# Extending the four-bank expert pipeline of the last pair back into the second half of the pair before it, across the vector, tensor and scalar engines

A Trainium2 kernel in raw Bass, reviewed for correctness before it was run.

## The reference

~~~python
import numpy as np
import jax
import jax.numpy as jnp
def _softmax(x, axis=-1):
    return jax.nn.softmax(x, axis=axis)
def _gelu(x):
    return jax.nn.gelu(x, approximate=True)
def _silu(x):
    return jax.nn.silu(x)
def _sigmoid(x):
    return jax.nn.sigmoid(x)
def _layernorm(x, axis=-1, eps=1e-05):
    m = jnp.mean(x, axis=axis, keepdims=True)
    v = jnp.var(x, axis=axis, keepdims=True)
    return (x - m) / jnp.sqrt(v + eps)
def _scatter_add(tgt, idx, src, axis=0):
    return tgt.at[idx].add(src)
def _segment_sum(src, seg, n):
    return jax.ops.segment_sum(src, seg, n)
kernel_name = 'mk_adaln_attn_ffn_d1_seqx_r8_04c0f9'
def setup_inputs(seed: int=0):
    np.random.seed(seed)
    _w = jnp.asarray
    def _rec_inputs():
        import jax
        import jax.numpy as jnp
        _rk = jax.random.key(seed)
        x = -0.0003929 + 0.9999 * jax.random.normal(jax.random.fold_in(_rk, 1), (8, 128, 128), jnp.float32)
        _lenS = 128 - jax.random.randint(jax.random.fold_in(_rk, 7), (8,), 0, max(1, 128 // 4) + 1, jnp.int32)
        _lenS2 = 128 - jax.random.randint(jax.random.fold_in(_rk, 8), (8,), 0, max(1, 128 // 4) + 1, jnp.int32)
        itok_B_0_63 = jax.random.randint(jax.random.fold_in(_rk, 11), (8,), 0, 64, jnp.int32)
        condB_zX = jax.random.uniform(jax.random.fold_in(_rk, 12), (8,), jnp.float32, 0.0, 0.983423)
        condB_zY = jax.random.uniform(jax.random.fold_in(_rk, 13), (8,), jnp.float32, 0.0, 0.979075)
        condB_zR = jax.random.uniform(jax.random.fold_in(_rk, 14), (8,), jnp.float32, 0.0, 0.9968)
        return (x, itok_B_0_63, condB_zX, condB_zY, condB_zR)
    x, itok_B_0_63, condB_zX, condB_zY, condB_zR = _rec_inputs()
    def _L0_cond_setup():
        import jax, jax.numpy as jnp
        import numpy as np
        NUM_CATEGORIES = 64
        INPUT_DIM = 128
        HIDDEN_DIM = 128
        B = 32
        S = 64
        key = jax.random.key(seed)
        kx, kc, kw = jax.random.split(key, 3)
        x = jax.random.normal(kx, (B, S, INPUT_DIM), dtype=jnp.float32)
        cat_ids = jax.random.randint(kc, (B,), 0, NUM_CATEGORIES, dtype=jnp.int32)
        W = 0.02 * jax.random.normal(kw, (NUM_CATEGORIES, INPUT_DIM, HIDDEN_DIM), dtype=jnp.float32)
        b = jnp.zeros((NUM_CATEGORIES, HIDDEN_DIM), dtype=jnp.float32)
        return {'x': x, 'cat_ids': cat_ids, 'W': W, 'b': b}
    _L0_cond_all = _L0_cond_setup()
    _L0_cond_in = {k: v for k, v in _L0_cond_all.items() if k in ('W', 'b')}
    del _L0_cond_all
    def _L0_attn_setup():
        import jax, jax.numpy as jnp
        import numpy as np
        import math
        D_MODEL = 128
        N_HEADS = 16
        D_HEAD = D_MODEL // N_HEADS
        LSR_RANK = 32
        B, T = (4, 256)
        key = jax.random.key(seed)
        ks = jax.random.split(key, 11)
        s = 1.0 / math.sqrt(D_MODEL)
        x = jax.random.normal(ks[0], (B, T, D_MODEL), dtype=jnp.float32)
        Wq = jax.random.uniform(ks[1], (D_MODEL, D_MODEL), minval=-s, maxval=s)
        bq = jax.random.uniform(ks[2], (D_MODEL,), minval=-s, maxval=s)
        Wk = jax.random.uniform(ks[3], (D_MODEL, D_MODEL), minval=-s, maxval=s)
        bk = jax.random.uniform(ks[4], (D_MODEL,), minval=-s, maxval=s)
        Wv = jax.random.uniform(ks[5], (D_MODEL, D_MODEL), minval=-s, maxval=s)
        bv = jax.random.uniform(ks[6], (D_MODEL,), minval=-s, maxval=s)
        Wo = jax.random.uniform(ks[7], (D_MODEL, D_MODEL), minval=-s, maxval=s)
        bo = jax.random.uniform(ks[8], (D_MODEL,), minval=-s, maxval=s)
        Wq_lsr = jax.random.normal(ks[9], (N_HEADS, D_HEAD, LSR_RANK)) / math.sqrt(D_HEAD)
        Wk_lsr = jax.random.normal(ks[10], (N_HEADS, D_HEAD, LSR_RANK)) / math.sqrt(D_HEAD)
        return {'x': x, 'Wq': Wq, 'bq': bq, 'Wk': Wk, 'bk': bk, 'Wv': Wv, 'bv': bv, 'Wo': Wo, 'bo': bo, 'Wq_lsr': Wq_lsr, 'Wk_lsr': Wk_lsr}
    _L0_attn_all = _L0_attn_setup()
    _L0_attn_in = {k: v for k, v in _L0_attn_all.items() if k in ('Wq', 'bq', 'Wk', 'bk', 'Wv', 'bv', 'Wo', 'bo', 'Wq_lsr', 'Wk_lsr')}
    del _L0_attn_all
    def _L0_cond2_setup():
        import jax, jax.numpy as jnp
        import numpy as np
        key = jax.random.key(seed)
        k1, k2, k3, k4 = jax.random.split(key, 4)
        B, H, W = (64, 128, 128)
        return {'y': jax.random.uniform(k1, (B, H, W), dtype=jnp.float32), 'zX': jax.random.uniform(k2, (B, 1), dtype=jnp.float32), 'zY': jax.random.uniform(k3, (B, 1), dtype=jnp.float32), 'zR': jax.random.uniform(k4, (B, 1), dtype=jnp.float32), 'dx': 1, 'dy': 1}
    _L0_cond2_all = _L0_cond2_setup()
    _L0_cond2_in = {k: v for k, v in _L0_cond2_all.items() if k in ()}
    del _L0_cond2_all
    def _L0_ffn_setup():
        import jax, jax.numpy as jnp
        import numpy as np
        E = 8
        TOP_K = 2
        D = 128
        H = 2 * D
        key = jax.random.key(seed)
        k0, k1, k2, k3, k4 = jax.random.split(key, 5)
        scale = 0.02
        x = jax.random.normal(k0, (4, 256, D), dtype=jnp.float32)
        Wg = jax.random.normal(k1, (D, E), dtype=jnp.float32) * scale
        W1 = jax.random.normal(k2, (E, D, H), dtype=jnp.float32) * scale
        W2 = jax.random.normal(k3, (E, D, H), dtype=jnp.float32) * scale
        W3 = jax.random.normal(k4, (E, H, D), dtype=jnp.float32) * scale
        return {'x': x, 'Wg': Wg, 'W1': W1, 'W2': W2, 'W3': W3}
    _L0_ffn_all = _L0_ffn_setup()
    _L0_ffn_in = {k: v for k, v in _L0_ffn_all.items() if k in ('Wg', 'W1', 'W2', 'W3')}
    del _L0_ffn_all
    return {'x': x, 'itok_B_0_63': itok_B_0_63, 'condB_zX': condB_zX, 'condB_zY': condB_zY, 'condB_zR': condB_zR, 'L0_cond_W': _L0_cond_in['W'], 'L0_cond_b': _L0_cond_in['b'], 'L0_attn_Wq': _L0_attn_in['Wq'], 'L0_attn_bq': _L0_attn_in['bq'], 'L0_attn_Wk': _L0_attn_in['Wk'], 'L0_attn_bk': _L0_attn_in['bk'], 'L0_attn_Wv': _L0_attn_in['Wv'], 'L0_attn_bv': _L0_attn_in['bv'], 'L0_attn_Wo': _L0_attn_in['Wo'], 'L0_attn_bo': _L0_attn_in['bo'], 'L0_attn_Wq_lsr': _L0_attn_in['Wq_lsr'], 'L0_attn_Wk_lsr': _L0_attn_in['Wk_lsr'], 'L0_ffn_Wg': _L0_ffn_in['Wg'], 'L0_ffn_W1': _L0_ffn_in['W1'], 'L0_ffn_W2': _L0_ffn_in['W2'], 'L0_ffn_W3': _L0_ffn_in['W3']}
def reference(x, itok_B_0_63, condB_zX, condB_zY, condB_zR, L0_cond_W, L0_cond_b, L0_attn_Wq, L0_attn_bq, L0_attn_Wk, L0_attn_bk, L0_attn_Wv, L0_attn_bv, L0_attn_Wo, L0_attn_bo, L0_attn_Wq_lsr, L0_attn_Wk_lsr, L0_ffn_Wg, L0_ffn_W1, L0_ffn_W2, L0_ffn_W3):
    import jax
    import jax.numpy as jnp
    def _L0_cond_ref(x, cat_ids, W, b):
        import jax, jax.numpy as jnp
        import numpy as np
        NUM_CATEGORIES = 64
        INPUT_DIM = 128
        HIDDEN_DIM = 128
        B = 32
        S = 64
        selected_W = W[cat_ids]
        selected_b = b[cat_ids]
        out = jnp.einsum('bsd,bdh->bsh', x, selected_W) + selected_b[:, None, :]
        return out
    def _L0_attn_ref(x, Wq, bq, Wk, bk, Wv, bv, Wo, bo, Wq_lsr, Wk_lsr):
        import jax, jax.numpy as jnp
        import numpy as np
        import math
        D_MODEL = 128
        N_HEADS = 16
        D_HEAD = D_MODEL // N_HEADS
        LSR_RANK = 32
        B, T = (4, 256)
        Bq, Tq, _ = x.shape
        def split_heads(y):
            return y.reshape(Bq, Tq, N_HEADS, D_HEAD).transpose(0, 2, 1, 3)
        q = split_heads(x @ Wq.T + bq)
        k = split_heads(x @ Wk.T + bk)
        v = split_heads(x @ Wv.T + bv)
        q_lr = jnp.einsum('bhtd,hdr->bhtr', q, Wq_lsr)
        k_lr = jnp.einsum('bhtd,hdr->bhtr', k, Wk_lsr)
        scale = 1.0 / math.sqrt(max(LSR_RANK, 1))
        scores = jnp.einsum('bhir,bhjr->bhij', q_lr, k_lr) * scale
        causal_mask = jnp.triu(jnp.ones((Tq, Tq), dtype=bool), k=1)
        scores = jnp.where(causal_mask, jnp.float32(-jnp.inf), scores)
        attn = jax.nn.softmax(scores, axis=-1)
        y = jnp.einsum('bhij,bhjd->bhid', attn, v)
        y = y.transpose(0, 2, 1, 3).reshape(Bq, Tq, D_MODEL)
        return y @ Wo.T + bo
    def _L0_cond2_ref(y, zX, zY, zR, dx, dy):
        import jax, jax.numpy as jnp
        import numpy as np
        yp_x = jnp.pad(y, ((0, 0), (0, 0), (1, 1)), mode='reflect')
        lap_x = (yp_x[:, :, :-2] - 2.0 * y + yp_x[:, :, 2:]) / (dx * dx)
        yp_y = jnp.pad(y, ((0, 0), (1, 1), (0, 0)), mode='reflect')
        lap_y = (yp_y[:, :-2, :] - 2.0 * y + yp_y[:, 2:, :]) / (dy * dy)
        du_dt = zX[:, :, None] * lap_x + zY[:, :, None] * lap_y + zR[:, :, None] * y * (1.0 - y)
        return du_dt
    def _L0_ffn_ref(x, Wg, W1, W2, W3):
        import jax, jax.numpy as jnp
        import numpy as np
        E = 8
        TOP_K = 2
        D = 128
        H = 2 * D
        logits = jnp.einsum('bsd,de->bse', x, Wg)
        top_vals, top_idx = jax.lax.top_k(logits, TOP_K)
        probs = jax.nn.softmax(top_vals, axis=-1)
        onehot = jax.nn.one_hot(top_idx, E, dtype=x.dtype)
        weights = jnp.einsum('bsk,bske->bse', probs, onehot)
        out = jnp.zeros_like(x)
        for e in range(E):
            u = jnp.einsum('bsd,dh->bsh', x, W1[e])
            v = jnp.einsum('bsd,dh->bsh', x, W2[e])
            h = u * jax.nn.sigmoid(u) * v
            y = jnp.einsum('bsh,hd->bsd', h, W3[e])
            out = out + y * weights[..., e][..., None]
        return out
    x = x + _L0_attn_ref(_L0_cond_ref(x, itok_B_0_63, L0_cond_W, L0_cond_b), L0_attn_Wq, L0_attn_bq, L0_attn_Wk, L0_attn_bk, L0_attn_Wv, L0_attn_bv, L0_attn_Wo, L0_attn_bo, L0_attn_Wq_lsr, L0_attn_Wk_lsr)
    x = x + _L0_ffn_ref(_L0_cond2_ref(x, condB_zX[:, None], condB_zY[:, None], condB_zR[:, None], 1, 1), L0_ffn_Wg, L0_ffn_W1, L0_ffn_W2, L0_ffn_W3)
    return x
_drawn_inputs = setup_inputs
def setup_inputs(seed=0):
    import zlib
    import numpy as np
    out = dict(_drawn_inputs(seed))
    spreads = {'L0_cond_b': (0.0, 0.1)}
    factors = {'condB_zX': 2.922,
     'condB_zY': 4.148,
     'L0_cond_W': 3.619,
     'L0_attn_Wq': 8.0,
     'L0_attn_bq': 8.0,
     'L0_attn_Wk': 8.0,
     'L0_attn_bk': 8.0,
     'L0_attn_Wq_lsr': 8.0,
     'L0_attn_Wk_lsr': 8.0}
    for name, (base, spread) in spreads.items():
        noise = np.random.default_rng([zlib.crc32(name.encode()), seed]).standard_normal(out[name].shape)
        drawn = base * np.exp(spread * noise) if base else spread * noise
        out[name] = jnp.asarray(drawn.astype(out[name].dtype))
    for name, factor in factors.items():
        out[name] = (out[name] * factor).astype(out[name].dtype)
    return out
~~~

## The kernel before

This version passed the check below.

Parts that the change does not touch are left out, as marked.

~~~python
import concourse.bass as bass
from concourse import mybir
from contextlib import ExitStack
def adaln_attention_reaction_moe(
    nc: bass.Bass,
    x: bass.AP,
    category: bass.AP,
    coef_x: bass.AP,
    coef_y: bass.AP,
    coef_r: bass.AP,
    cond_w: bass.AP,
    cond_b: bass.AP,
    wq: bass.AP,
    bq: bass.AP,
    wk: bass.AP,
    bk: bass.AP,
    wv: bass.AP,
    bv: bass.AP,
    wo: bass.AP,
    bo: bass.AP,
    wq_lsr: bass.AP,
    wk_lsr: bass.AP,
# ... lines 23 to 27 left out
):
# ... lines 29 to 33 left out
    ALU = mybir.AluOpType
    ACT = mybir.ActivationFunctionType
    AX = mybir.AxisListType.X
    B, T, D = x.shape
    CATS = cond_w.shape[0]
    H, DH, RANK = wq_lsr.shape
    E, _, HID = w1.shape
    PAIRS = B // 2
    HALF = B // 2
    QR = 4
    QC = H // QR
    SLOTS = 2 * E
    GROUPS = 2 * QR
    PARTS = 3
    STACK = PARTS * PARTS * DH
    SCALE = float(RANK) ** -0.5
    MASKED = -1e30
    assert D == T == H * DH == 128 and HID == 256 and B == 8 and QC == 4
    ctx = ExitStack()
    with ctx:
        def sb(name, shape, dt=F32):
            return ctx.enter_context(nc.sbuf_tensor(name, shape, dt))
        def pb(name):
            return ctx.enter_context(nc.psum_tensor(name, [128, 512], F32))
        def sem(name):
            return ctx.enter_context(nc.semaphore(name))
        def stack_of(p, i):
            return stack[:, i, :, :] if p == 1 else stack_kept[:, p - 2, i, :, :]
        def group_at(f, s, ahead):
            n = (s + 9) // 2
            if s % 2 == 0 or (n >= GROUPS and not ahead):
                return None
            return (f + 1, n) if n < GROUPS else (f + 2, n - GROUPS)
        def tail_bank(p, s):
            if isinstance(p, int) and p == 0 and s < SLOTS - 1:
                return ps_y[s % 2][:, 0:2 * T]
            return ps_s[(s // 2 + s % 2 + 1) % 2][:, 0:2 * T]
        def uv_bank(f, s):
            ring = ps_uv + [ps_t, ps_m] if isinstance(f, int) and f == PAIRS - 1 else ps_uv
            return ring[s % len(ring)]
        def hidden_of(f, s):
            ring = [hidden[:, 0, :, :], hidden[:, 1, :, :]]
            if isinstance(f, int) and f == PAIRS - 1:
                ring += [y_nat[:, :, :], yT[:, :, :]]
            return ring[s % len(ring)]
        def silu_of(f, s):
            ring = [silu_u[:, 0, :], silu_u[:, 1, :]]
            if isinstance(f, int) and f == PAIRS - 1:
                ring.append(du_part[:, :, :].rearrange("h b t -> h (b t)"))
            return ring[s % len(ring)]
        def q_bank(half):
            return ps_uv[0] if half else ps_y[0]
        def k_bank(half):
            return ps_uv[1] if half else ps_y[1]
        def later(p):
            return not isinstance(p, int) or p > 0
        x_nat = sb("x_nat", [T, B, D])
        cond_w_sb = sb("cond_w_sb", [D, B, D])
        cond_b_sb = sb("cond_b_sb", [CATS, D])
        proj_w = sb("proj_w", [128, 3, D])
        wk_nat = sb("wk_nat", [128, D])
        lsr_nat = sb("lsr_nat", [128, 2, RANK])
        cols_in = sb("cols_in", [128, 3])
        bo_rows = sb("bo_rows", [T, D])
        cat_row = sb("cat_row", [1, B], I32)
        cat_i = sb("cat_i", [CATS, B], I32)
        coef_rows = sb("coef_rows", [T, 3, B])
        w_gate_sb = sb("w_gate_sb", [D, E])
        w12_nat = sb("w12_nat", [D, 2, E, HID])
        w3_sb = sb("w3_sb", [128, E, 2, D])
        ident = sb("ident", [128, 128])
        ident_b = sb("ident_b", [128, 128], BF16)
        causal_b = sb("causal_b", [T, QC, T], BF16)
        head_rows = sb("head_rows", [128, H])
        stencil = sb("stencil", [T, T])
        part_i = sb("part_i", [CATS, 1], I32)
        part_f = sb("part_f", [CATS, 1])
        expert_i = sb("expert_i", [T, 4, E], I32)
# ... lines 112 to 127 left out
        qk_rest = sb("qk_rest", [128, 2, 2 * T])
        k_head = sb("k_head", [128, 2, QR, QC, T])
        stack_kept = sb("stack_kept", [STACK, PAIRS - 2, 2, H, 2 * T], BF16)
        v_all = sb("v_all", [T, PAIRS, 2, D])
# ... lines 132 to 140 left out
        yT_raw = sb("yT_raw", [128, 2, T])
        y_nat = sb("y_nat", [T, 2, D])
        yT = sb("yT", [128, 2, T])
        x1 = sb("x1", [T, 2, D + 2])
        side_sum = sb("side_sum", [T, 2, D])
        react = sb("react", [T, 2, D])
        react_x = sb("react_x", [T, 2, D])
        du_part = sb("du_part", [T, 2, D])
        du = sb("du", [T, 2, D])
        duT = sb("duT", [D, 2, T])
# ... lines 151 to 162 left out
        tanh_u = sb("tanh_u", [128, 2, 2 * T])
        silu_u = sb("silu_u", [128, 2, 2 * T])
        hidden = sb("hidden", [128, 2, 2, T])
        acc = sb("acc", [T, 2, D])
        result = sb("result", [T, 2, D])
        q_trip = nc.dram_tensor("q_trip", [PAIRS, PARTS, DH, H, 2 * T], BF16).ap()
        k_trip = nc.dram_tensor("k_trip", [PAIRS, 2 * PARTS - 1, DH, H, 2 * T], BF16).ap()
        ps_uv = [pb("ps_uv0"), pb("ps_uv1")]
        ps_s = [pb("ps_s0"), pb("ps_s1")]
        ps_t = pb("ps_t")
        ps_y = [pb("ps_y0"), pb("ps_y1")]
        ps_m = pb("ps_m")
        in_x = [sem("in_x0"), sem("in_x1")]
        in_cat = sem("in_cat")
# ... lines 177 to 269 left out
        silu_done = sem("silu_done")
        hid_done = sem("hid_done")
        y_done = sem("y_done")
        acc_done = sem("acc_done")
# ... lines 274 to 276 left out
        def _(sp):
# ... lines 278 to 282 left out
            def through_dram(p):
                for a in range(PARTS):
                    sp.wait_ge(part_cp[a], p)
                    sp.dma_start(q_trip[p, a].rearrange("d h t -> h d t"), qk_parts[:, p, a, 0, :])\
                      .then_inc(q_out[p], 16)
                    for row in ([a, a + PARTS] if a < PARTS - 1 else [a]):
                        sp.dma_start(k_trip[p, row].rearrange("d h t -> h d t"), qk_parts[:, p, a, 1, :])\
                          .then_inc(k_out[p], 16)
# ... lines 291 to 329 left out
        def _(pool):
# ... lines 331 to 381 left out
            def diffusion_terms(p):
                pool.wait_ge(x1_edges, p + 1)
                pool.tensor_tensor(side_sum[:, :, :], x1[:, :, 0:D], x1[:, :, 2:D + 2], ALU.add)\
                    .then_inc(side_done, 1)
                if not later(p):
                    return
                for b in range(2):
                    last = pool.tensor_scalar(react[:, b, :], x1[:, b, 1:D + 1], coef_p[:, 2, b:b + 1],
# ... lines 390 to 429 left out
            place_gates(0)
            def body(f, ahead):
                if ahead:
                    for b in range(2):
                        stage_values(f + 2, b)
# ... lines 435 to 440 left out
        def _(act):
# ... lines 442 to 446 left out
            def exps(p, g):
                G = GROUPS * p + g
                act.wait_ge(max_done, G + 1)
                if g >= 2 or later(p):
                    act.wait_ge(pT_done, G - 1)
                if g % QR == 0 and later(p):
                    act.wait_ge(inv_done, 2 * p - 1 + g // QR)
                for c in range(QC):
                    last = nc.scalar.activation(probs[:, g % 2, c, :], ps_s[g % 2][:, T * c:T * c + T], ACT.Exp,
                                                bias=neg_max[:, g % 2, c:c + 1],
                                                accum_out=row_sum[:, g // QR, c, g % QR:g % QR + 1])
                last.then_inc(exp_done, 1)
            def copy_probsT(p, g):
                G = GROUPS * p + g
                act.wait_ge(pT_done, G + 1)
                if g >= 2 or later(p):
                    act.wait_ge(av_done, G - 1)
                nc.scalar.activation(probsT[:, g % 2, :, :], ps_t[:, :].rearrange("j (c i) -> j c i", c=QC), ACT.Copy)\
                    .then_inc(pT_cp, 1)
            def copy_yT(p):
                act.wait_ge(yT_mm, p + 1)
                nc.scalar.activation(yT[:, :, :], tail_bank(p, 10).rearrange("h (b i) -> h b i", b=2), ACT.Identity,
                                     bias=cols_in[:, 2:3]).then_inc(yT_cp, 1)
            def copy_duT(p):
                act.wait_ge(duT_mm, p + 1)
                nc.scalar.activation(duT[:, :, :], tail_bank(p, 14).rearrange("d (b s) -> d b s", b=2), ACT.Copy)\
                    .then_inc(duT_cp, 1)
            def tanh_slot(f, s):
                act.wait_ge(uv_done, SLOTS * f + s + 1)
                if s >= 2:
                    act.wait_ge(silu_done, SLOTS * f + s - 1)
                nc.scalar.activation(tanh_u[:, s % 2, :], uv_bank(f, s)[:, 0:2 * T], ACT.Tanh, scale=0.5)\
                    .then_inc(tanh_done, 1)
            def tanh_gap(f):
                act.wait_ge(gap_done, f + 1)
                nc.scalar.activation(gap_t[:, :], gap[:, :], ACT.Tanh, scale=0.5).then_inc(gap_tanh, 1)
            def copy_xT(half):
                act.wait_ge(xT_mm, half + 1)
                if half:
                    act.wait_ge(hT_mm, half)
                nc.scalar.activation(xT[:, :, :],
                                     ps_uv[0][:, :].rearrange("d (b t) -> d b t", b=HALF), ACT.Copy).then_inc(xT_cp, 1)
            def copy_q(half):
                act.wait_ge(q_mm, half + 1)
                nc.scalar.activation(qk_all[:, 2 * half:2 * half + 2, 0, :],
                                     q_bank(half)[:, :].rearrange("h (p t) -> h p t", p=2), ACT.Identity,
                                     bias=cols_in[:, 1:2]).then_inc(q_cp, 1)
            def copy_v(half):
                act.wait_ge(v_mm, half + 1)
                nc.scalar.activation(v_all[:, 2 * half:2 * half + 2, :, :],
                                     ps_uv[0][:, :].rearrange("t (p b h) -> t p b h", p=2, b=2), ACT.Copy)\
                    .then_inc(v_cp, 1)
            def first_part(p):
                act.wait_ge(q_cp, p // 2 + 1)
                act.wait_ge(k_cp, p // 2 + 1)
                nc.scalar.activation(qk_parts[:, p, 0, :, :], qk_all[:, p, :, :], ACT.Copy).then_inc(part_cp[0], 1)
            def second_part(p):
                act.wait_ge(rest_done, p)
# ... lines 505 to 547 left out
            copy_probsT(1, 3)
            def body(f, ahead):
                for s in range(SLOTS):
                    if s == 11:
                        copy_yT(f + 1)
# ... lines 553 to 555 left out
                    if s == 1:
                        tanh_gap(f)
                    if group_at(f, s - 1, ahead):
                        exps(*group_at(f, s - 1, ahead))
                    if group_at(f, s - 2, ahead):
                        copy_probsT(*group_at(f, s - 2, ahead))
            with act.Fori(0, PAIRS - 2) as f:
                body(f, True)
            body(PAIRS - 2, False)
            for s in range(SLOTS):
                tanh_slot(PAIRS - 1, s)
                if s == 1:
                    tanh_gap(PAIRS - 1)
        @block.vector
        def _(dve):
# ... lines 571 to 574 left out
            def copy_probsT(p, g):
                G = GROUPS * p + g
                dve.wait_ge(pT_done, G + 1)
                if g >= 2 or later(p):
                    dve.wait_ge(av_done, G - 1)
                nc.vector.tensor_copy(probsT[:, g % 2, :, :], ps_t[:, :].rearrange("j (c i) -> j c i", c=QC))\
                    .then_inc(pT_cp, 1)
            def stage_first_values():
# ... lines 583 to 587 left out
            def mask_keys(r):
                for c in range(QC):
                    h = QR * c + r
                    last = nc.vector.tensor_scalar(k_head[:, :, r, c, :],
                                                   qk_all[:, 0, 1, :].rearrange("k (b t) -> k b t", b=2),
                                                   head_rows[:, h:h + 1], None, ALU.mult)
                last.then_inc(k_masked, 1)
            def copy_yraw(p):
                dve.wait_ge(av_done, GROUPS * p + GROUPS)
                nc.vector.tensor_copy(yT_raw[:, :, :], ps_m[:, 0:2 * T].rearrange("h (b i) -> h b i", b=2))\
                    .then_inc(yraw_cp, 1)
            def invert_sums(p, b):
# ... lines 600 to 602 left out
            def norm_y(p):
                dve.wait_ge(ytr_done, p + 1)
                dve.wait_ge(inv_done, 2 * p + 2)
                nc.vector.tensor_tensor(
                    y_nat[:, :, :].rearrange("i b (h d) -> i (b h) d", h=H),
                    tail_bank(p, 9).rearrange("i (n d) -> i n d", d=DH),
                    inv_sum[:, :].rearrange("i (n a) -> i n a", a=1).to_broadcast([T, 2 * H, DH]),
                    ALU.mult).then_inc(ynorm_done, 1)
            def copy_yT(p):
                dve.wait_ge(yT_mm, p + 1)
                nc.vector.tensor_scalar(yT[:, :, :].rearrange("h b i -> h (b i)"), tail_bank(p, 10),
                                        cols_in[:, 2:3], None, ALU.add).then_inc(yT_cp, 1)
            def copy_duT(p):
# ... lines 616 to 638 left out
            def diffuse(p):
                dve.wait_ge(side_done, p + 1)
                dve.wait_ge(rx_done, p + 1)
                for b in range(2):
                    nc.vector.scalar_tensor_tensor(du_part[:, b, :], side_sum[:, b, :], coef_p[:, 0, b:b + 1],
                                                   react_x[:, b, :], ALU.mult, ALU.add).then_inc(dup_done, 1)
                dve.wait_ge(lap_done, p + 1)
                for b in range(2):
                    dve.wait_ge(dup_done, 2 * p + b + 1)
                    last = nc.vector.scalar_tensor_tensor(du[:, b, :], tail_bank(p, 13)[:, D * b:D * b + D],
                                                          coef_p[:, 1, b:b + 1], du_part[:, b, :],
                                                          ALU.mult, ALU.add)
                last.then_inc(du_done, 1)
            def split_duT(p):
                if later(p):
                    dve.wait_ge(uv_done, SLOTS * p)
                dve.wait_ge(duT_cp, p + 1)
                flat = duT[:, :, :].rearrange("d b t -> d (b t)")
                nc.vector.tensor_copy(duT_hi[:, :], flat).then_inc(duh_cp, 1)
                dve.wait_ge(duh_cp, p + 1)
                nc.vector.tensor_tensor(duT_lo[:, :], flat, duT_hi[:, :].bitcast(F32), ALU.subtract)\
                    .then_inc(dul_cp, 1)
            def rank_experts(f):
                dve.wait_ge(lg_mm, f + 1)
                nc.vector.tensor_copy(logits[:, :, :], tail_bank(f, 15)[:, 0:2 * E].rearrange("t (b e) -> t b e", b=2))
                for b in range(2):
                    last = nc.vector.max(top8[:, b, :], tail_bank(f, 15)[:, E * b:E * b + E])
                last.then_inc(top_done, 1)
                dve.wait_ge(top_done, f + 1)
                nc.vector.tensor_tensor(gap[:, :].rearrange("t (b a) -> t b a", a=1), top8[:, :, 0:1],
                                        top8[:, :, 1:2], ALU.subtract).then_inc(gap_done, 1)
                for b in range(2):
                    last = nc.vector.max_index(top_i[:, b, :], top8[:, b, :], logits[:, b, :])
                last.then_inc(index_done, 1)
                dve.wait_ge(index_done, f + 1)
                nc.vector.tensor_copy(top_f[:, :, :], top_i[:, :, 0:2]).then_inc(index_f, 1)
            def weigh_experts(f):
                dve.wait_ge(index_f, f + 1)
                nc.vector.tensor_tensor(same[:, :, :], expert_f[:, :, :],
                                        top_f[:, :, :].rearrange("t b (k a) -> t (b k) a", a=1)
                                        .to_broadcast([T, 4, E]), ALU.is_equal).then_inc(compared, 1)
                dve.wait_ge(gap_tanh, f + 1)
                for k, sign in enumerate((0.25, -0.25)):
                    nc.vector.tensor_scalar(gate2[:, :, k:k + 1], gap_t[:, :].rearrange("t (b a) -> t b a", a=1),
                                            sign, 0.25, ALU.mult, ALU.add).then_inc(gate2_done, 1)
            def silu(f, s):
                dve.wait_ge(tanh_done, SLOTS * f + s + 1)
                if isinstance(f, int) and f == PAIRS - 1 and s >= 3:
                    dve.wait_ge(hid_done, SLOTS * f + s - 2)
                nc.vector.scalar_tensor_tensor(silu_of(f, s), tanh_u[:, s % 2, :], 1.0,
                                               uv_bank(f, s)[:, 0:2 * T], ALU.add, ALU.mult).then_inc(silu_done, 1)
            def gate_hidden(f, s):
                dve.wait_ge(silu_done, SLOTS * f + s + 1)
                if isinstance(f, int) and f == PAIRS - 1 and s >= 4:
                    dve.wait_ge(y_done, SLOTS * f + s - 3)
                nc.vector.tensor_tensor(hidden_of(f, s).rearrange("h b t -> h (b t)"), silu_of(f, s),
                                        uv_bank(f, s)[:, 2 * T:4 * T], ALU.mult).then_inc(hid_done, 1)
            def add_expert(f, e):
                dve.wait_ge(y_done, SLOTS * f + 2 * e + 2)
                if e == 0:
                    dve.wait_ge(gates_done, f + 1)
                else:
                    dve.wait_ge(acc_done, E * f + e)
                if e == E - 1:
                    dve.wait_ge(out_done, 16 * f + 1)
                for b in range(2):
                    base = x1[:, b, 1:D + 1] if e == 0 else acc[:, b, :]
                    into = result[:, b, :] if e == E - 1 else acc[:, b, :]
                    last = nc.vector.scalar_tensor_tensor(into, ps_y[e % 2][:, D * b:D * b + D],
                                                          gates[:, b, e:e + 1], base, ALU.mult, ALU.add)
                last.then_inc(acc_done, 1)
            def bias_h(half):
                dve.wait_ge(hT_mm, half + 1)
                part = slice(HALF * half, HALF * half + HALF)
                nc.vector.tensor_tensor(hT[:, part, :], ps_uv[1][:, :].rearrange("d (b t) -> d b t", b=HALF),
                                        cond_bias[:, part].rearrange("d (b a) -> d b a", a=1)
                                        .to_broadcast([D, HALF, T]), ALU.add).then_inc(hT_cp, 1)
            def bias_k(half):
                dve.wait_ge(k_mm, half + 1)
                nc.vector.tensor_scalar(qk_all[:, 2 * half:2 * half + 2, 1, :],
                                        k_bank(half)[:, :].rearrange("h (p t) -> h p t", p=2), bk_fold[:, 0:1], None,
                                        ALU.add).then_inc(k_cp, 1)
# ... lines 721 to 742 left out
            nc.vector.scalar_tensor_tensor(
                fold[:, :].rearrange("k (h d) -> k h d", h=H), ps_t[:, 0:128].rearrange("k (h d) -> k h d", h=H), SCALE,
                head_rows[:, :].rearrange("k (h a) -> k h a", a=1).to_broadcast([128, H, DH]), ALU.mult, ALU.mult)\
                .then_inc(fold_cp, 1)
# ... lines 747 to 758 left out
            dve.wait_ge(wo_tr, 1)
            nc.vector.tensor_copy(proj_wT[:, 2, :], ps_m[:, 0:128]).then_inc(wo_cp, 1)
            def prepare_coefficients():
                def rows(i):
                    return coef_rows[:, i, :].rearrange("t (p b) -> t p b", b=2)
                dve.wait_ge(in_coef, 48)
                nc.vector.tensor_copy(coef[:, :, 0, :], rows(0)).then_inc(coef_done, 1)
# ... lines 766 to 774 left out
                if g >= 2:
                    copy_probsT(0, g - 2)
                if g == QR:
                    invert_sums(0, 0)
                if g in fill:
                    fill[g]()
            row_max(1, 0)
            copy_probsT(0, GROUPS - 2)
            row_max(1, 1)
            copy_probsT(0, GROUPS - 1)
            invert_sums(0, 1)
            copy_yraw(0)
            norm_y(0)
            row_max(1, 2)
            copy_yT(0)
            w1_rest(3)
            dve.wait_ge(xbo_done, 2)
            dve.wait_ge(coef_done, 4)
            first_residual(0)
            react_first_pair()
            row_max(1, 3)
            diffuse(0)
            copy_duT(0)
            split_duT(0)
            invert_sums(1, 0)
            row_max(1, 4)
            def body(f, ahead):
                for s in range(SLOTS):
                    if s >= 3 and s % 2 == 1:
                        add_expert(f, (s - 3) // 2)
                    if s >= 2 and s % 2 == 0 and group_at(f, s - 1, ahead):
                        row_max(*group_at(f, s - 1, ahead))
                    if s == 8:
                        invert_sums(f + 1, 1)
                    if s == 9:
                        copy_yraw(f + 1)
                    if s == 10:
                        norm_y(f + 1)
                    if s == 12:
                        first_residual(f + 1)
                    if s == 14:
                        diffuse(f + 1)
                    if s == SLOTS - 1:
                        split_duT(f + 1)
                    if s == 0:
                        rank_experts(f)
                    silu(f, s)
                    gate_hidden(f, s)
                    if s == 1:
                        weigh_experts(f)
                if ahead:
                    invert_sums(f + 2, 0)
                    row_max(f + 2, QR)
                add_expert(f, E - 1)
            with dve.Fori(0, PAIRS - 2) as f:
                body(f, True)
            body(PAIRS - 2, False)
            rank_experts(PAIRS - 1)
            for s in range(SLOTS + 1):
                if s < SLOTS:
                    silu(PAIRS - 1, s)
                if s == 1:
                    weigh_experts(PAIRS - 1)
                if s >= 1:
                    gate_hidden(PAIRS - 1, s - 1)
                if s >= 5 and s % 2 == 1:
                    add_expert(PAIRS - 1, (s - 5) // 2)
            for e in range(E - 2, E):
                add_expert(PAIRS - 1, e)
        @block.tensor
        def _(pe):
            mm = nc.tensor.matmul
            def transpose_x(half):
                pe.wait_ge(in_x[half], 16)
                if half:
                    pe.wait_ge(v_cp, half)
                for b in range(HALF):
                    last = nc.tensor.transpose(ps_uv[0][:, T * b:T * b + T], x_nat[:, HALF * half + b, :], ident[:, :])
                last.then_inc(xT_mm, 1)
            def condition(half):
                pe.wait_ge(xT_cp, half + 1)
                if half:
                    pe.wait_ge(hT_cp, half)
                for b in range(HALF):
                    pe.wait_ge(in_cond_w[HALF * half + b], 16)
                    last = mm(ps_uv[1][:, T * b:T * b + T], cond_w_sb[:, HALF * half + b, :],
                              xT[:, b, :], start=True, stop=True)
                last.then_inc(hT_mm, 1)
            def project_q(half):
                pe.wait_ge(hT_cp, half + 1)
                if half:
                    pe.wait_ge(xT_cp, half + 1)
                mm(q_bank(half)[:, :], proj_wT[:, 0, :], hT[:, HALF * half:HALF * half + HALF, :],
                   start=True, stop=True).then_inc(q_mm, 1)
            def project_k(half):
                mm(k_bank(half)[:, :], wkT[:, :], hT[:, HALF * half:HALF * half + HALF, :],
                   start=True, stop=True).then_inc(k_mm, 1)
            def project_v(half):
                pe.wait_ge(q_cp if half else xT_cp, half + 1)
                for b in range(HALF):
                    last = mm(ps_uv[0][:, D * b:D * b + D], hT[:, HALF * half + b, :], proj_wT[:, 1, :],
                              start=True, stop=True)
                last.then_inc(v_mm, 1)
            def scores(p, g):
                G = GROUPS * p + g
                b, r = g // QR, g % QR
                first_pair = isinstance(p, int) and p == 0
                if first_pair:
                    pe.wait_ge(q_cp, 1)
                    pe.wait_ge(k_masked, r + 1)
                elif isinstance(p, int) and p == 1:
                    if g == 0:
                        pe.wait_ge(q_in[1], 16)
                        pe.wait_ge(k_in[1], 16)
                elif r == 0:
                    pe.wait_ge(stack_in[b], 16 * (p - 1))
                if g >= 2 or later(p):
                    pe.wait_ge(exp_done, G - 1)
                if later(p) and g == 5:
                    pe.wait_ge(top_done, p)
                elif 2 <= g <= 4 and not (isinstance(p, int) and p < 2):
                    pe.wait_ge({2: yT_cp, 3: x1_done, 4: duT_cp}[g], p)
                mm(ps_s[g % 2][:, :], ident_b[:, :], causal_b[:, :, :], start=True, stop=False, skip_group_check=True)
                if first_pair:
                    last = mm(ps_s[g % 2][:, :], qk_all[:, 0, 0, T * b:T * b + T], k_head[:, b, r, :, :],
                              start=False, stop=True, skip_group_check=True)
                else:
                    for c in range(QC):
                        h = QR * c + r
# ... lines 904 to 907 left out
            def transpose_probs(p, g):
                G = GROUPS * p + g
                pe.wait_ge(exp_done, G + 1)
                if g >= 1 or later(p):
                    pe.wait_ge(pT_cp, G)
                for c in range(QC):
                    last = nc.tensor.transpose(ps_t[:, T * c:T * c + T], probs[:, g % 2, c, :], ident[:, :])
                last.then_inc(pT_done, 1)
            def weigh_values(p, g):
                b, r = g // QR, g % QR
                pe.wait_ge(pT_cp, GROUPS * p + g + 1)
                if r == 0:
                    pe.wait_ge(v_staged, 2 * p + b + 1)
                if g == 0 and later(p):
                    pe.wait_ge(yraw_cp, p)
                for c in range(QC):
                    last = mm(ps_m[32 * c:32 * c + 32, T * b:T * b + T], v_pad[:, QC * b + c, 32 * r:32 * r + 32],
                              probsT[:, g % 2, c, :], start=r == 0, stop=r == QR - 1)
                last.then_inc(av_done, 1)
# ... lines 927 to 930 left out
                last.then_inc(ytr_done, 1)
            def transpose_y_back(p):
                pe.wait_ge(ynorm_done, p + 1)
                for b in range(2):
                    last = nc.tensor.transpose(tail_bank(p, 10)[:, T * b:T * b + T], y_nat[:, b, :], ident[:, :])
                last.then_inc(yT_mm, 1)
            def project_out(p):
                pe.wait_ge(yT_cp, p + 1)
                for b in range(2):
                    last = mm(tail_bank(p, 11)[:, D * b:D * b + D], yT[:, b, :], proj_wT[:, 2, :], start=True, stop=True)
                last.then_inc(o_done, 1)
            def laplace_tokens(p):
                pe.wait_ge(x1_done, p + 1)
                mm(tail_bank(p, 13), stencil[:, :], x1[:, :, 1:D + 1], start=True, stop=True).then_inc(lap_done, 1)
            def transpose_du(p):
                pe.wait_ge(du_done, p + 1)
                for b in range(2):
                    last = nc.tensor.transpose(tail_bank(p, 14)[:, T * b:T * b + T], du[:, b, :], ident[:, :])
                last.then_inc(duT_mm, 1)
            def score_experts(p):
                pe.wait_ge(duT_cp, p + 1)
                for b in range(2):
                    last = mm(tail_bank(p, 15)[:, E * b:E * b + E], duT[:, b, :], w_gate_sb[:, :], start=True, stop=True)
                last.then_inc(lg_mm, 1)
            def expert_up(f, s):
                e, c = s // 2, s % 2
                if s == 0:
                    pe.wait_ge(dul_cp, f + 1)
                ring = 4 if isinstance(f, int) and f == PAIRS - 1 else 2
                if s >= ring:
                    pe.wait_ge(hid_done, SLOTS * f + s - ring + 1)
                for i in range(2):
                    w_hi = w12_hi[:, i, e, 128 * c:128 * c + 128]
                    w_lo = w12_lo[:, i, e, 128 * c:128 * c + 128]
                    into = uv_bank(f, s)[:, 2 * T * i:2 * T * i + 2 * T]
                    mm(into, w_hi, duT_hi[:, :], start=True, stop=False)
                    mm(into, w_hi, duT_lo[:, :], start=False, stop=False)
                    last = mm(into, w_lo, duT_hi[:, :], start=False, stop=True)
                last.then_inc(uv_done, 1)
            def expert_down(f, s):
                e, c = s // 2, s % 2
                pe.wait_ge(hid_done, SLOTS * f + s + 1)
                if c == 0 and e >= 2:
                    pe.wait_ge(acc_done, E * f + e - 1)
                for b in range(2):
                    last = mm(ps_y[e % 2][:, D * b:D * b + D], hidden_of(f, s)[:, b, :], w3_sb[:, e, c, :],
                              start=c == 0 and b == 0, stop=c == 1, skip_group_check=True)
                last.then_inc(y_done, 1)
            def keep_busy(n):
                for _ in range(n):
                    nc.tensor.transpose(ps_m[:, 0:128], ident[:, :], ident[:, :])
            pe.wait_ge(c_id, 2)
            keep_busy(13)
            pe.wait_ge(in_lsr, 32)
            for i in range(2):
                last = nc.tensor.transpose(ps_s[1][0:RANK, 128 * i:128 * i + 128], lsr_nat[:, i, :], ident[:, :])
            last.then_inc(lsr_tr, 1)
            transpose_x(0)
            pe.wait_ge(lsr_cp, 1)
            mm(ps_t[:, 0:128], lsrT[:, 1, :], lsrT[:, 0, :], start=True, stop=True).then_inc(fold_mm, 1)
            pe.wait_ge(in_proj, 32)
            for i in range(2):
# ... lines 993 to 1011 left out
            pe.wait_ge(in_wo, 16)
            nc.tensor.transpose(ps_m[:, 0:128], proj_w[:, 2, :], ident[:, :]).then_inc(wo_tr, 1)
            pe.wait_ge(c_id, 3)
            pe.wait_ge(c_causal, 2)
# ... lines 1016 to 1026 left out
            transpose_probs(0, GROUPS - 1)
            weigh_values(0, GROUPS - 2)
            weigh_values(0, GROUPS - 1)
            transpose_probs(1, 0)
            transpose_y(0)
            scores(1, 2)
            transpose_y_back(0)
            transpose_probs(1, 1)
            weigh_values(1, 0)
            project_out(0)
            scores(1, 3)
            weigh_values(1, 1)
            pe.wait_ge(c_stencil, 6)
            laplace_tokens(0)
            transpose_probs(1, 2)
            weigh_values(1, 2)
            transpose_du(0)
            scores(1, 4)
            transpose_probs(1, 3)
            pe.wait_ge(in_gate, 16)
            score_experts(0)
            pe.wait_ge(lo_done, 2 * QC)
            pe.wait_ge(in_w3, 16)
            def body(f, ahead):
                for s in range(SLOTS):
                    expert_up(f, s)
                    if group_at(f, s, ahead):
                        scores(*group_at(f, s, ahead))
                    if s >= 1:
                        expert_down(f, s - 1)
                    if group_at(f, s - 2, ahead):
                        transpose_probs(*group_at(f, s - 2, ahead))
                    if group_at(f, s - 3, ahead):
                        weigh_values(*group_at(f, s - 3, ahead))
                    if s == 9:
                        transpose_y(f + 1)
                    if s == 10:
                        transpose_y_back(f + 1)
                    if s == 11:
                        project_out(f + 1)
                    if s == 13:
                        laplace_tokens(f + 1)
                    if s == 14:
                        transpose_du(f + 1)
                    if s == SLOTS - 1:
                        score_experts(f + 1)
                expert_down(f, SLOTS - 1)
            with pe.Fori(0, PAIRS - 2) as f:
                body(f, True)
            body(PAIRS - 2, False)
            for s in range(SLOTS + 3):
                if s < SLOTS:
                    expert_up(PAIRS - 1, s)
                if s >= 3:
                    expert_down(PAIRS - 1, s - 3)
_INS = ["x", "itok_B_0_63", "condB_zX", "condB_zY", "condB_zR", "L0_cond_W", "L0_cond_b", "L0_attn_Wq", "L0_attn_bq",
        "L0_attn_Wk", "L0_attn_bk", "L0_attn_Wv", "L0_attn_bv", "L0_attn_Wo", "L0_attn_bo", "L0_attn_Wq_lsr",
        "L0_attn_Wk_lsr", "L0_ffn_Wg", "L0_ffn_W1", "L0_ffn_W2", "L0_ffn_W3"]
_OUT = ((8, 128, 128), "float32")
def kernel(**inputs):
    import numpy as _np
    import concourse.bacc as _bacc
    from concourse import mybir as _mybir
    from concourse.bass_utils import run_bass_kernel_spmd as _run
    nc = _bacc.Bacc("TRN2", target_bir_lowering=False, num_devices=1)
    arrays, args = {}, []
    for name in _INS:
        a = _np.ascontiguousarray(inputs[name])
        arrays[f"in_{name}_dram"] = a
        args.append(nc.dram_tensor(f"in_{name}_dram", a.shape, _mybir.dt.from_np(a.dtype), kind="ExternalInput").ap())
    shape, dtype = _OUT
    args.append(nc.dram_tensor("out_dram", shape, _mybir.dt.from_np(_np.dtype(dtype)), kind="ExternalOutput").ap())
    adaln_attention_reaction_moe(nc, *args)
    r = _run(nc, [arrays], core_ids=[0])
    return r.results[0]["out_dram"]
~~~

## The change

The last pair already ran its expert feed-forward on four PSUM banks, with four hidden buffers and three silu buffers. This version starts that deeper ring at slot 10 of the pair before, once the attention work has released `ps_t` and `ps_m`, and carries it through to the end without draining between the two pairs. `roomy(f, s)` selects the deep ring. The extra buffers move to `k_head`, which only the first pair's scores use, and gating, down projection and expert accumulation are delayed by one, three and five slots. `rank_experts` is also split, so that the first silu of a pair is not held behind the index work.

~~~diff
--- before.py
+++ after.py
@@ -67,21 +67,18 @@
         def tail_bank(p, s):
             if isinstance(p, int) and p == 0 and s < SLOTS - 1:
                 return ps_y[s % 2][:, 0:2 * T]
             return ps_s[(s // 2 + s % 2 + 1) % 2][:, 0:2 * T]
+        def roomy(f, s):
+            return isinstance(f, int) and SLOTS * f + s >= SLOTS * (PAIRS - 2) + 10
         def uv_bank(f, s):
-            ring = ps_uv + [ps_t, ps_m] if isinstance(f, int) and f == PAIRS - 1 else ps_uv
-            return ring[s % len(ring)]
+            return (ps_uv + [ps_t, ps_m])[s % 4] if roomy(f, s) else ps_uv[s % 2]
         def hidden_of(f, s):
-            ring = [hidden[:, 0, :, :], hidden[:, 1, :, :]]
-            if isinstance(f, int) and f == PAIRS - 1:
-                ring += [y_nat[:, :, :], yT[:, :, :]]
-            return ring[s % len(ring)]
+            ring = [hidden[:, 0, :, :], hidden[:, 1, :, :], k_head[:, 0, 0, 0:2, :], k_head[:, 0, 0, 2:4, :]]
+            return ring[s % 4] if roomy(f, s) else ring[s % 2]
         def silu_of(f, s):
-            ring = [silu_u[:, 0, :], silu_u[:, 1, :]]
-            if isinstance(f, int) and f == PAIRS - 1:
-                ring.append(du_part[:, :, :].rearrange("h b t -> h (b t)"))
-            return ring[s % len(ring)]
+            ring = [silu_u[:, 0, :], silu_u[:, 1, :], k_head[:, 0, 1, 0:2, :].rearrange("h b t -> h (b t)")]
+            return ring[(SLOTS * f + s + 2) % 3] if roomy(f, s) else ring[s % 2]
         def q_bank(half):
             return ps_uv[0] if half else ps_y[0]
         def k_bank(half):
             return ps_uv[1] if half else ps_y[1]
@@ -472,9 +469,9 @@
                 nc.scalar.activation(duT[:, :, :], tail_bank(p, 14).rearrange("d (b s) -> d b s", b=2), ACT.Copy)\
                     .then_inc(duT_cp, 1)
             def tanh_slot(f, s):
                 act.wait_ge(uv_done, SLOTS * f + s + 1)
-                if s >= 2:
+                if s >= 2 or roomy(f, s):
                     act.wait_ge(silu_done, SLOTS * f + s - 1)
                 nc.scalar.activation(tanh_u[:, s % 2, :], uv_bank(f, s)[:, 0:2 * T], ACT.Tanh, scale=0.5)\
                     .then_inc(tanh_done, 1)
             def tanh_gap(f):
@@ -663,8 +660,9 @@
                 nc.vector.tensor_copy(logits[:, :, :], tail_bank(f, 15)[:, 0:2 * E].rearrange("t (b e) -> t b e", b=2))
                 for b in range(2):
                     last = nc.vector.max(top8[:, b, :], tail_bank(f, 15)[:, E * b:E * b + E])
                 last.then_inc(top_done, 1)
+            def index_experts(f):
                 dve.wait_ge(top_done, f + 1)
                 nc.vector.tensor_tensor(gap[:, :].rearrange("t (b a) -> t b a", a=1), top8[:, :, 0:1],
                                         top8[:, :, 1:2], ALU.subtract).then_inc(gap_done, 1)
                 for b in range(2):
@@ -682,15 +680,15 @@
                     nc.vector.tensor_scalar(gate2[:, :, k:k + 1], gap_t[:, :].rearrange("t (b a) -> t b a", a=1),
                                             sign, 0.25, ALU.mult, ALU.add).then_inc(gate2_done, 1)
             def silu(f, s):
                 dve.wait_ge(tanh_done, SLOTS * f + s + 1)
-                if isinstance(f, int) and f == PAIRS - 1 and s >= 3:
+                if roomy(f, s):
                     dve.wait_ge(hid_done, SLOTS * f + s - 2)
                 nc.vector.scalar_tensor_tensor(silu_of(f, s), tanh_u[:, s % 2, :], 1.0,
                                                uv_bank(f, s)[:, 0:2 * T], ALU.add, ALU.mult).then_inc(silu_done, 1)
             def gate_hidden(f, s):
                 dve.wait_ge(silu_done, SLOTS * f + s + 1)
-                if isinstance(f, int) and f == PAIRS - 1 and s >= 4:
+                if roomy(f, s):
                     dve.wait_ge(y_done, SLOTS * f + s - 3)
                 nc.vector.tensor_tensor(hidden_of(f, s).rearrange("h b t -> h (b t)"), silu_of(f, s),
                                         uv_bank(f, s)[:, 2 * T:4 * T], ALU.mult).then_inc(hid_done, 1)
             def add_expert(f, e):
@@ -799,10 +797,12 @@
             invert_sums(1, 0)
             row_max(1, 4)
             def body(f, ahead):
                 for s in range(SLOTS):
-                    if s >= 3 and s % 2 == 1:
+                    if s >= 3 and s % 2 == 1 and not roomy(f, s):
                         add_expert(f, (s - 3) // 2)
+                    if s >= 13 and s % 2 == 1 and roomy(f, s):
+                        add_expert(f, (s - 5) // 2)
                     if s >= 2 and s % 2 == 0 and group_at(f, s - 1, ahead):
                         row_max(*group_at(f, s - 1, ahead))
                     if s == 8:
                         invert_sums(f + 1, 1)
@@ -818,28 +818,34 @@
                         split_duT(f + 1)
                     if s == 0:
                         rank_experts(f)
                     silu(f, s)
-                    gate_hidden(f, s)
+                    if not roomy(f, s):
+                        gate_hidden(f, s)
+                    elif roomy(f, s - 1):
+                        gate_hidden(f, s - 1)
+                    if s == 0:
+                        index_experts(f)
                     if s == 1:
                         weigh_experts(f)
                 if ahead:
                     invert_sums(f + 2, 0)
                     row_max(f + 2, QR)
-                add_expert(f, E - 1)
+                    add_expert(f, E - 1)
             with dve.Fori(0, PAIRS - 2) as f:
                 body(f, True)
             body(PAIRS - 2, False)
             rank_experts(PAIRS - 1)
-            for s in range(SLOTS + 1):
-                if s < SLOTS:
-                    silu(PAIRS - 1, s)
-                if s == 1:
+            for n in range(SLOTS * (PAIRS - 1), SLOTS * PAIRS + 1):
+                if n < SLOTS * PAIRS:
+                    silu(n // SLOTS, n % SLOTS)
+                gate_hidden((n - 1) // SLOTS, (n - 1) % SLOTS)
+                if n == SLOTS * (PAIRS - 1):
+                    index_experts(PAIRS - 1)
+                if n == SLOTS * (PAIRS - 1) + 1:
                     weigh_experts(PAIRS - 1)
-                if s >= 1:
-                    gate_hidden(PAIRS - 1, s - 1)
-                if s >= 5 and s % 2 == 1:
-                    add_expert(PAIRS - 1, (s - 5) // 2)
+                if n % 2 == 1:
+                    add_expert((n - 5) // SLOTS, (n - 5) % SLOTS // 2)
             for e in range(E - 2, E):
                 add_expert(PAIRS - 1, e)
         @block.tensor
         def _(pe):
@@ -955,11 +961,10 @@
             def expert_up(f, s):
                 e, c = s // 2, s % 2
                 if s == 0:
                     pe.wait_ge(dul_cp, f + 1)
-                ring = 4 if isinstance(f, int) and f == PAIRS - 1 else 2
-                if s >= ring:
-                    pe.wait_ge(hid_done, SLOTS * f + s - ring + 1)
+                if s >= 2 or roomy(f, s):
+                    pe.wait_ge(hid_done, SLOTS * f + s - (3 if roomy(f, s) else 1))
                 for i in range(2):
                     w_hi = w12_hi[:, i, e, 128 * c:128 * c + 128]
                     w_lo = w12_lo[:, i, e, 128 * c:128 * c + 128]
                     into = uv_bank(f, s)[:, 2 * T * i:2 * T * i + 2 * T]
@@ -1051,10 +1056,12 @@
                 for s in range(SLOTS):
                     expert_up(f, s)
                     if group_at(f, s, ahead):
                         scores(*group_at(f, s, ahead))
-                    if s >= 1:
+                    if s >= 1 and not roomy(f, s):
                         expert_down(f, s - 1)
+                    if s >= 12 and roomy(f, s):
+                        expert_down(f, s - 3)
                     if group_at(f, s - 2, ahead):
                         transpose_probs(*group_at(f, s - 2, ahead))
                     if group_at(f, s - 3, ahead):
                         weigh_values(*group_at(f, s - 3, ahead))
@@ -1069,17 +1076,17 @@
                     if s == 14:
                         transpose_du(f + 1)
                     if s == SLOTS - 1:
                         score_experts(f + 1)
-                expert_down(f, SLOTS - 1)
+                if ahead:
+                    expert_down(f, SLOTS - 1)
             with pe.Fori(0, PAIRS - 2) as f:
                 body(f, True)
             body(PAIRS - 2, False)
-            for s in range(SLOTS + 3):
-                if s < SLOTS:
-                    expert_up(PAIRS - 1, s)
-                if s >= 3:
-                    expert_down(PAIRS - 1, s - 3)
+            for n in range(SLOTS * (PAIRS - 1), SLOTS * PAIRS + 3):
+                expert_down((n - 3) // SLOTS, (n - 3) % SLOTS)
+                if n < SLOTS * PAIRS:
+                    expert_up(n // SLOTS, n % SLOTS)
 _INS = ["x", "itok_B_0_63", "condB_zX", "condB_zY", "condB_zR", "L0_cond_W", "L0_cond_b", "L0_attn_Wq", "L0_attn_bq",
         "L0_attn_Wk", "L0_attn_bk", "L0_attn_Wv", "L0_attn_bv", "L0_attn_Wo", "L0_attn_bo", "L0_attn_Wq_lsr",
         "L0_attn_Wk_lsr", "L0_ffn_Wg", "L0_ffn_W1", "L0_ffn_W2", "L0_ffn_W3"]
 _OUT = ((8, 128, 128), "float32")
~~~

## The check

The check is the build for the chip, then a run in the instruction-level simulator with its race detector on. The run must end, and the outputs must be finite and agree with the reference within bounds. The ways it can end:

A. it passes
B. a data race: two accesses to the same memory (SBUF, PSUM or DRAM) that nothing orders, a PSUM bank conflict among them
C. a semaphore race: a wait that different increments can meet, or an increment or clear that is not ordered with a wait and can change what the wait sees
D. deadlock or hang: instructions wait on each other for ever, whether the build finds the cycle, the simulator stops, or the run times out
E. NaN or inf turns up in an output or on the way
F. wrong values: finite, but they differ from the reference by more than the check allows
G. a read of memory that was never written or still holds another tile's data, or an access out of bounds
H. the build refuses the kernel: no space, an operand or instruction that the hardware rules do not allow, or a check of the builder such as low-precision accumulation
I. the chip stops the program with an error

## The review, before the run

Constants: PAIRS = 4, SLOTS = 16, E = 8. `roomy` holds from global slot 42, which is pair 2 slot 10, and never for a symbolic `f`. The two loop trips therefore keep the shallow schedule.

**PSUM ring (`uv_bank`).** Slot 42 takes `ps_t`. PE has passed `weigh_values(3, 7)` at s = 8, whose `pT_cp` wait covers the last copy out of `ps_t`. Slot 43 takes `ps_m`, after `transpose_y(3)` at s = 9. The wait lines of that function are not shown, but it consumes `yT_raw`, so it must follow `copy_yraw(3)`. Slots 44 and 45 reuse the banks of 40 and 41. `hid_done >= 16f + s - 3` gives 41 and 42, which is exact. Safe.

**Hidden ring.** Slot 44 returns to `hidden[:, 0]`, last used by slot 40, and waits for `y_done >= 41`. Safe. `k_head` was last read by pair 0's scores, far earlier on PE. Shapes `[128, 2, 128]` match.

**Silu ring.** `(16f + s + 2) % 3` gives slots 42, 43, 44 the indices 2, 0, 1. Buffers 0 and 1 were last used by slots 40 and 41. The waits `hid_done >= 41` and `>= 42` cover them. Safe.

**tanh_u.** The added wait at pair 3 slots 0 and 1 requires slot n - 2. Safe.

**Counts.** PE issues no down projection at s = 10 and 11, then slots 41 to 44 in the body, then 45 to 63 in the tail. Gates cover 42 to 46 in the body and 47 to 63 in the tail. Adds are experts 4 and 5 at s = 13 and 15, then (2,6) at n = 49, (2,7) at n = 51, (3,0) at n = 53. Nothing is dropped or doubled.

**Deadlock.** `split_duT(3)` waits for `uv_done >= 48`. `expert_up(2, 15)` needs `hid_done >= 44`, already reached by the DVE. `expert_down(2, 14)` needs `acc_done >= 22`, which `add_expert(2, 5)` at s = 15 gives. `expert_down(3, 4)` needs 25, from `add_expert(3, 0)` at n = 53, ahead of PE's n = 55. No cycle found.

**`ps_y` across the pair boundary (least trust).** `expert_down` is unchanged. Its accumulator guard is `if c == 0 and e >= 2: pe.wait_ge(acc_done, E * f + e - 1)`. For experts 0 and 1 of a pair there is no such wait.

The old code was safe because DVE program order placed `add_expert(f, E - 1)` before any gate of the next pair. The `hid_done` wait therefore implied that both banks had been read.

The new tail on the DVE at n = 49 runs `silu(3, 1)`, `gate_hidden(3, 0)`, `weigh_experts(3)`, and only then `add_expert(2, 6)`, which reads `ps_y[0]`.

PE at n = 51 runs `expert_down(3, 0)`, which writes `ps_y[0]` with `start=True` after only `hid_done >= 49`. `gate_hidden(3, 0)` posts that value before the add. PE's other recent waits are 48 and 47, which are earlier still. Nothing orders the write after the read.

PE can start while the DVE is still in `weigh_experts`, so old sums can be cleared or the bank touched by both engines. The PSUM page of the Trainium skill says such same-bank access is not arbitrated.

The same happens for expert 1. `expert_down(3, 2)` needs `hid_done >= 51`, from `gate_hidden(3, 2)` at n = 51, while `add_expert(2, 7)` on `ps_y[1]` follows that gate. Waiting for `acc_done >= 23` and `>= 24` there would close both.

**`gates` (second doubt).** `weigh_experts(3)` now precedes `add_expert(2, 6)` and `(2, 7)`, which still read pair 2's values from the single `gates` buffer. Unless the unseen `place_gates` waits on `acc_done`, the pool engine can overwrite them.

Numerics and dtypes are otherwise unchanged. Wrong sums would follow from the `ps_y` overlap, but the race detector should report it first.

A 4%, B 88%, C 1%, D 2%, E 0.5%, F 3%, G 0.5%, H 0.5%, I 0.5%

Forecast: B

## The result

The version failed with a data race.

~~~text
PsumBankConflict: PSUM bank conflict (core 0): PE WRITE(ps_y0) and the earlier DVE READ(ps_y0) both use PSUM bank 5, partitions 0-31, and nothing orders them: the earlier instruction is DVE instruction #324 and engine PE is only synchronized with DVE instructions through #319. Two engines may not access one 2048-byte PSUM bank within the same 32-partition quadrant at the same time, reads included and whether or not their bytes overlap (here partitions 0-127 on DVE and 0-127 on PE): the bank is one single-ported RAM per partition and the hardware does not arbitrate. On trn2 the NEFF runs to completion and NRT reports TRAINIUM_NC_ERROR_TYPE_PSUM_COLLISION (NRT_EXEC_COMPLETED_WITH_ERR, code 1004), a colliding read can return corrupted data and a colliding Activation or DVE write is mostly dropped; measured for every pairing of a PE write, an Activation read or write and a DVE read or write in one block, clean across quadrants and across banks. Order the two with a semaphore wait, or put them on different banks. (neuron-cc's scheduler fences such pairs, in a pass concourse does not run; Tile serializes the accesses to each PSUM bank.)
Prior Instruction I-1449 : DVE TensorScalarPtr out=[dt.float32@acc_set+128:[[256, 128], [1, 128]]] in=[dt.float32@ps_y0_set+128:[[512, 128], [1, 128]], dt.float32@gates_set+14:[[16, 128], [1, 1]], dt.float32@acc_set+128:[[256, 128], [1, 128]]] op0=AluOpType.mult reverse0=False op1=AluOpType.add reverse1=False apply_transpose=False is_tensor_scalar_addr=False is_scalar_tensor_tensor=True is_tensor_tensor_scan=False negate_second_output=False  update:S[acc_done]++1
Current Instruction I-2589 :  PE Matmult wait:S[hid_done]>=49 out=[dt.float32@ps_y0_set:[[512, 128], [1, 128]]] in=[dt.float32@w3_sb_set:[[2048, 128], [1, 128]], dt.float32@hidden_set:[[512, 128], [1, 128]]] start_tensor_calc=True stop_tensor_calc=False tile_size=(128, 128) tile_position=(0, 0) 
~~~

## The repair

A later version passed the same check. Against the failing version:

~~~diff
--- before.py
+++ after.py
@@ -969,19 +969,19 @@
                     w_lo = w12_lo[:, i, e, 128 * c:128 * c + 128]
                     into = uv_bank(f, s)[:, 2 * T * i:2 * T * i + 2 * T]
                     mm(into, w_hi, duT_hi[:, :], start=True, stop=False)
                     mm(into, w_hi, duT_lo[:, :], start=False, stop=False)
                     last = mm(into, w_lo, duT_hi[:, :], start=False, stop=True)
                 last.then_inc(uv_done, 1)
             def expert_down(f, s):
                 e, c = s // 2, s % 2
                 pe.wait_ge(hid_done, SLOTS * f + s + 1)
-                if c == 0 and e >= 2:
+                if c == 0 and (e >= 2 or roomy(f, s)):
                     pe.wait_ge(acc_done, E * f + e - 1)
                 for b in range(2):
                     last = mm(ps_y[e % 2][:, D * b:D * b + D], hidden_of(f, s)[:, b, :], w3_sb[:, e, c, :],
                               start=c == 0 and b == 0, stop=c == 1, skip_group_check=True)
                 last.then_inc(y_done, 1)
             def keep_busy(n):
                 for _ in range(n):
                     nc.tensor.transpose(ps_m[:, 0:128], ident[:, :], ident[:, :])
             pe.wait_ge(c_id, 2)
~~~

## Why

**The fault.** Two accesses to `ps_y[0]` are left without an order where pair 2 hands over to pair 3. Pair 2 is the `body(PAIRS - 2, False)` call and pair 3 is the tail. The down projection of an expert writes `ps_y[e % 2]`, and `add_expert` on the DVE reads it. The only explicit guard on reuse is in `expert_down`, which the change did not touch:

`if c == 0 and e >= 2:`
`    pe.wait_ge(acc_done, E * f + e - 1)`

Experts 0 and 1 of a pair have no such wait. In the earlier version they did not need it. There the DVE ran `add_expert(f, E - 1)` at the end of `body`, before any gate of the next pair. `pe.wait_ge(hid_done, SLOTS * f + s + 1)` at slot 0 of the next pair therefore implied that both banks had been read.

In the second half of pair 2 the change moves the adds later (`(s - 5) // 2` instead of `(s - 3) // 2`). It also puts the final `add_expert(f, E - 1)` under `if ahead:`. For pair 2, experts 6 and 7 are now added in the tail, at n = 49 and n = 51.

At n = 49 the DVE issues these in order:
- `silu(3, 1)`;
- `gate_hidden(3, 0)`, which brings `hid_done` to 49;
- the three instructions of `weigh_experts(3)`;
- the two of `add_expert(2, 6)`.

On PE, n = 51 opens with `expert_down(3, 0)`, which waits for `hid_done >= 49` and nothing more. PE's previous `hid_done` waits, at n = 50, were for 48 and 47.

**Match with the tool.** The DVE instruction reads `ps_y0` at +128, which is b = 1. It reads `gates` at +14, which is 8·1 + 6, so expert 6. The PE matmul waits for `hid_done>=49` and reads `w3_sb` and `hidden` at offset 0, so it is `expert_down(3, 0)`.

PE is synchronized through #319 and the read is #324. If #319 is `gate_hidden(3, 0)`, then three `weigh_experts` instructions and two adds end exactly at #324. The numbering itself is not printed, but the fit is exact.

The reported pair touches disjoint columns of one bank. The b = 0 read, #323, is just as unordered, and it covers the very columns that this matmul overwrites.

**The repair.** It changes one line:

`if c == 0 and (e >= 2 or roomy(f, s)):`

For pair 2, `roomy` starts at slot 10, where e is already at least 5, so nothing changes there. For symbolic `f`, `roomy` is false. The edit therefore adds exactly two waits:
- `expert_down(3, 0)` waits for `acc_done >= 23`, which is the increment of `add_expert(2, 6)`;
- `expert_down(3, 2)` waits for `acc_done >= 24`, which is the increment of `add_expert(2, 7)`.

Each increment sits on the second of the two reads, so this cures the ordering and does not merely silence the check. It does not deadlock. The DVE work up to the 23rd add needs `uv_done` of 50 and `y_done` of at most 46, and PE has issued both before n = 51. Up to the 24th add it needs `uv_done` of 52 and `y_done` of 48, and PE has issued both before n = 53. No line of the repair is unrelated.

**Not settled.** The run stopped at `ps_y0`. That `ps_y1` would have conflicted in the same way at `expert_down(3, 2)` follows from the code, but no run shows it. `weigh_experts(3)` still precedes the last adds of pair 2, and the repaired version passes like that. Whatever protects `gates` is among the lines left out.

## On a chip

Harm is possible on the chip as well. The PSUM page of the Trainium skill says that a TensorE write meeting a VectorE read in one bank and quadrant is not arbitrated, ends with status 1004 and can return wrong data, and by the code the matmul could also overwrite sums of expert 6 before they are added. Whether the two would really coincide in time on silicon is not shown.

## The review in hindsight

The review was right. The deciding step was to ask what the unchanged guard on `ps_y` had relied on: "The old code was safe because DVE program order placed `add_expert(f, E - 1)` before any gate of the next pair." It then listed the new DVE order at n = 49 and set `hid_done >= 49` against the place of `add_expert(2, 6)`. The tool named that same bank and wait value, and its `gates` offset gives that same expert. The two values it proposed, `acc_done >= 23` and `>= 24`, are what the repaired condition yields.

Its second doubt, about `gates`, stayed open because `place_gates` is left out. The repaired version keeps that order and passes, so the doubt did not turn into a failure of this check.

## What to carry to other kernels

When a consumer is moved later in a software pipeline, list every producer that reuses the consumer's buffer and recompute what each existing wait now implies. A wait on one semaphore may have covered a second buffer only through the program order of the other engine, and reordering that engine can remove the cover without touching the wait. Look first at guards that skip the opening iterations, such as `e >= 2`, once consecutive outer iterations are allowed to overlap. On PSUM, order the accesses of two engines per bank and quadrant, because even on disjoint columns of one bank they still conflict within a quadrant.
